# A change to a kernel

A Trainium2 kernel in raw Bass. Each change is traced through the code before it is run; then its result is given, and at the end why.

## The inputs

From the reference program:

~~~python
kernel_name = 'mk_gnn_resnorm_d2_gnn_r8_ce1a88'
~~~

The reference program's inputs, by name, type and shape:

~~~text
x: float32 [6250, 256]
src: int32 [206250]
dst: int32 [206250]
edge_attr_128: float32 [206250, 128]
edge_attr_64: float32 [206250, 64]
L0_gnn_W_message: float32 [320, 256]
L0_gnn_mlp_W0: float32 [256, 256]
L0_gnn_mlp_b0: float32 [256]
L0_gnn_mlp_W1: float32 [256, 256]
L0_gnn_mlp_b1: float32 [256]
L0_gnn_mlp_W2: float32 [256, 256]
L0_gnn_mlp_b2: float32 [256]
L0_gnn_ln_aggr_scale: float32 [256]
L0_gnn_ln_aggr_bias: float32 [256]
L0_gnn_ln_out_scale: float32 [256]
L0_gnn_ln_out_bias: float32 [256]
L1_gnn_w_W: float32 [256, 256]
L1_gnn_w_b: float32 [256]
L1_gnn_ew_W: float32 [128, 256]
L1_gnn_ew_b: float32 [256]
L1_gnn_a_W: float32 [768, 1]
L1_gnn_a_b: float32 [1]
~~~

## The kernel

This version passes the check below. Parts that the changes do not touch are left out, as marked.

~~~python
from contextlib import ExitStack
import concourse.bass as bass
from concourse import mybir
ALU = mybir.AluOpType
ACT = mybir.ActivationFunctionType
F32 = mybir.dt.float32
BF16 = mybir.dt.bfloat16
I32 = mybir.dt.int32
U32 = mybir.dt.uint32
U16 = mybir.dt.uint16
AX = mybir.AxisListType
P = 128
GROUPS = (7, 7, 7, 7, 6)
TURN = len(GROUPS)
CH = sum(GROUPS)
TOFF = tuple(sum(GROUPS[:u]) for u in range(TURN))
L = 16
U = 2
TILES = L * U
EB = 4
SUMS = (5, 5, 5, 4, 4, 4, 4, 4)
HR = 4
SA = sum(SUMS)
NB_SUMS = len(SUMS)
# ... lines 25 to 30 left out
def sizes(n_nodes, n_edges):
# ... lines 32 to 35 left out
    chunks = -(-used // SA)
    block_chunks = (used + blocks) // CH + blocks
    return dict(used=used, tiles=tiles, blocks=blocks, gp=-(-used // P), passes=passes, most_passes=max(chunks * blocks, passes) + 2,
                chunks=chunks, block_chunks=block_chunks, rec_tiles=block_chunks * CH + blocks, sum_tiles=used + SA)
def build(nc, a, n_nodes, n_edges):
# ... lines 41 to 60 left out
    assert RT + CH <= RC * P
# ... lines 62 to 74 left out
    with ExitStack() as top:
        def sb(name, shape, dt=F32, ctx=top):
            return ctx.enter_context(nc.sbuf_tensor(name, shape, dt))
        def sem(name, ctx=top):
            return ctx.enter_context(nc.semaphore(name))
# ... lines 80 to 89 left out
        opened = sem("opened")
        def wait_alone(eng, *waits):
            waits = [(on, eng.to_reg(count)) for on, count in waits]
            eng.wait_ge(opened, 1)
            for on, count in waits:
                eng.wait_ge(on, count)
# ... lines 96 to 99 left out
        def pairs_over(row, many):
            pairs = row.rearrange("p (c w) -> p c w", w=2)
            return pairs.unsqueeze(1).to_broadcast([P, many, row.shape[1] // 2, 2])
# ... lines 103 to 151 left out
        with ExitStack() as ctx:
# ... lines 153 to 220 left out
            idx_in = stage_sem("idx_in")
# ... lines 222 to 249 left out
            def _(sp):
                sp.dma_start(dst_g[:], a["dst_groups"]).then_inc(idx_in, 16)
                sp.dma_start(dst_i[:], a["dst"]).then_inc(idx_in, 16)
                sp.dma_start(hi_i[:], a["src"]).then_inc(idx_in, 16)
                sp.dma_start(src_i[:], a["src"][:, 0:NTA]).then_inc(idx_in, 16)
# ... lines 255 to 257 left out
                for n, name in enumerate(("a_tgt", "a_nbr")):
# ... lines 259 to 279 left out
                for at, line in enumerate((block_i[:, 1:], tile_i, edges_i)):
# ... lines 281 to 301 left out
            def _(pe):
                for j, (g0, many) in enumerate(PIECES):
# ... lines 304 to 307 left out
                    for g in range(many):
# ... lines 309 to 327 left out
            def _(act):
# ... lines 329 to 333 left out
                for j, (g0, many) in enumerate(PIECES):
                    act.wait_ge(counted, j + 1)
                    wide = AT_ONCE * EIGHT
                    whole = banks[j % CELL_BANKS][:, 0:many * wide].rearrange("p (g t c) -> p g t c", g=many, c=EIGHT)
                    for u in range(4):
                        lanes = slice(u * 32, (u + 1) * 32)
                        ins = nc.scalar.copy(cells[lanes, g0:g0 + many, :].rearrange("p g (s c) -> p g s c", c=EIGHT),
# ... lines 341 to 343 left out
            def _(dve):
# ... lines 345 to 387 left out
                dve.wait_ge(idx_in, 4 * 16)
# ... lines 389 to 415 left out
                def pieces(*many):
                    for j in many:
# ... lines 418 to 443 left out
                link(v.tensor_scalar(cnt[:, 0:NB], cnt[:, 0:NB], 1.0 / SA, (SA - 1) / (2.0 * SA), ALU.mult, ALU.add))
# ... lines 445 to 451 left out
                link(v.scalar_tensor_tensor(begin[:, 0:NB], first[:, 0:NB], -float(SA), lo[:], ALU.mult, ALU.add))
# ... lines 453 to 460 left out
                link(v.scalar_tensor_tensor(tile_p[:], pass_n[:], float(SA), tile_p[:], ALU.mult, ALU.add))
# ... lines 462 to 498 left out
                link(v.tensor_scalar(cnt[:, 0:NB], cnt[:, 0:NB], 1.0 / CH, (CH - 1) / (2.0 * CH), ALU.mult, ALU.add))
# ... lines 500 to 506 left out
                link(v.scalar_tensor_tensor(first[:, 0:NB], first[:, 0:NB], float(CH), iota_h[:, 0:NB], ALU.mult, ALU.add))
# ... lines 508 to 527 left out
                link(v.tensor_copy(q_start[:], most[:]))
                link(v.tensor_scalar(over[:], q_cum[:, NS - 1:NS], float(NS), None, ALU.is_gt))
                link(v.tensor_scalar(left[:], cnt_p[:], over[:, 0:1], None, ALU.mult))
                link(v.tensor_scalar(redo[:], over[:], float(NS - 1), 1.0, ALU.mult, ALU.add))
                dve.wait_ge(sums_ready, 1)
                link(v.tensor_copy(block_c[:], banks[2][:, 0:NCK + 1]))
                link(v.tensor_scalar(c_turns[:, 0:1], cum[:, NB - 1:NB], 2.0, None, ALU.max))
                link(v.tensor_scalar(c_turns[:, 1:2], cum[:, NB - 1:NB], 2.0, -1.0, ALU.max, ALU.add))
                link(v.tensor_copy(c_block[:], block_c[:]))
                link(v.scalar_tensor_tensor(c_tile[:], gnum_c[:, 0:NCK + 1], float(CH), block_c[:], ALU.mult, ALU.add))
                link(v.memset(c_go[:, 0:1], 0.0))
                link(v.tensor_tensor(c_go[:, 1:NCK + 1], block_c[:, 1:NCK + 1], block_c[:, 0:NCK], ALU.is_equal))
                link(v.tensor_scalar(c_low[:], c_go[:], 1.0, -LOWEST, ALU.subtract, ALU.mult))
                link(v.tensor_scalar(block_c[:], block_c[:], float(P), float(LAST_ROWS), ALU.mult, ALU.add))
                link(v.tensor_scalar(c_tail[:], block_c[:], float(n_nodes - (P - LAST_ROWS)), None, ALU.min))
        with ExitStack() as ctx:
            rows = sb("rows", [P, SA, W0], F32, ctx)
            hot = [sb(f"hot{u}", [P, max(SUMS), P], F32, ctx) for u in range(HR)]
            picked = [sb(f"picked{j}", [P, max(SUMS)], I32, ctx) for j in range(NB_SUMS)]
            rel = sb("rel", [P, SA], F32, ctx)
            base_cur = sb("base_cur", [P, 1], F32, ctx)
            go = sb("go", [P, 1], F32, ctx)
            feats = sb("feats", [P, 2 * EB * P], F32, ctx)
            unused = sb("unused", [P, EB, D + 2], BF16, ctx)
            r_cur = sb("r_cur", [P, TILES], F32, ctx)
            fold = sb("fold", [P, U, L // 2, NBP], BF16, ctx)
            starts = sb("starts", [P, U, NBP], BF16, ctx)
            not_after = sb("not_after", [P, L, L], BF16, ctx)
            parts = sb("parts", [P, TILES, NBP + L], BF16, ctx)
            HALF = (NBP + L) // 2
            half = sb("half", [P, TILES, HALF], BF16, ctx)
            assert HALF % 2 == 1
            few = sb("few", [P, TILES, HALF // 2 + 1], BF16, ctx)
            hb = sb("hb", [P, TILES, NBP], BF16, ctx)
            rank = sb("rank", [P, TILES], BF16, ctx)
            rank_two = sb("rank_two", [P, TILES, 2], BF16, ctx)
            key_two = sb("key_two", [P, 3, TILES, 2], BF16, ctx)
            r_two = sb("r_two", [P, 3, TILES, 2], BF16, ctx)
            slot = sb("slot", [P, TILES, P], BF16, ctx)
            tagged = sb("tagged", [P, TILES, 3, 2, NBP], BF16, ctx)
            sorted_bf = sb("sorted_bf", [P, 3, N2], BF16, ctx)
            r_rest = sb("r_rest", [P, TILES], F32, ctx)
            out_rows = [sb(f"out_rows{u}", [P, P], F32, ctx) for u in range(U)]
            at_now = [sb(f"at_now{u}", [P, 1], I32, ctx) for u in range(U)]
            x_blk = sb("x_blk", [P, D], F32, ctx)
            s_cur = sb("s_cur", [P, W0], F32, ctx)
            s_t = sb("s_t", [P, (KC + 1) * P], F32, ctx)
            u_n = sb("u_n", [P, D], F32, ctx)
            u2 = sb("u2", [P, D], F32, ctx)
            stats = sb("stats", [P, 6], F32, ctx)
            mv = sb("mv", [P, 2], F32, ctx)
            rstd = sb("rstd", [P, 1], F32, ctx)
            std = sb("std", [P, 1], F32, ctx)
            eps = [sb(f"eps{n}", [P, 1], F32, ctx) for n in range(3)]
            h_t = sb("h_t", [P, KC, P], F32, ctx)
            lifted = s_t[:, 0:KC * P].rearrange("p (c n) -> p c n", c=KC)
            x1_cur = u_n
            x1_t = h_t
            tab = sb("tab", [P, HW], F32, ctx)
            p_cur = sb("p_cur", [P, 1], F32, ctx)
            dve_done = sem("dve_done2", ctx)
            f_in = [sem(f"f_in{k}", ctx) for k in range(2)]
            x_in = [sem(f"x_in{j}", ctx) for j in range(NB_SUMS)]
            e_in = [sem(f"e_in{j}", ctx) for j in range(NB_SUMS)]
            o = {n: sem(n, ctx) for n in (
                "y_ready", "logit_ready", "hb_ready", "tri_ready", "tri_kept", "paired", "looked", "halved", "ranked",
                "slot_ready", "tagged_ready", "sorted", "rows_ready", "at_ready", "summed", "hot_ready",
                "picked_ready", "tot_ready", "base_ready", "rel_ready", "go_ready", "keys_ready", "folded", "packed", "turned", "parts_ready", "seeded", "primed")}
            rows_out = sem("rows_out", ctx)
            nx = {n: sem("n_" + n, ctx) for n in (
                "x", "s", "sps", "st", "agg", "h0", "h0ps", "h0t", "y0", "y1", "y2", "lift0", "lift1",
                "res0", "res1", "res2", "back", "x1", "x1ps", "x1t", "hid", "tab", "tab_out", "x1_out", "dve", "p", "var", "std", "root")}
            block = ctx.enter_context(nc.Block())
            TR, ND, YT = banks[7][:, 0:(KC + 1) * P], banks[7][:, 0:D], banks[7][:, D:2 * D]
            TRI = banks[4][:, 0:N2]
            LOGITS = (banks[0], banks[1], banks[2], banks[3], banks[6])
            RING = [b for many in (5, 4, 5, 4, 5, 4, 5) for b in range(many)]
            assert len(RING) == TILES
            SINCE = [next(n for n in range(1, TILES + 1) if RING[(kk - n) % TILES] == RING[kk]) for kk in range(TILES)]
            def logits_of(kk):
                return LOGITS[RING[kk % TILES]][:, 0:D + 2]
            SORT, TURNED, S_PS = banks[4][:, 0:3 * N2], banks[4][0:N2, 3 * N2:3 * N2 + P], banks[5][:, 0:W0]
            assert 3 * N2 + P <= 512
            Y0, LOG0, SUM0 = 2 * EB, max(n - kk for kk, n in enumerate(SINCE)), NB_SUMS
            STARTS = [sum(SUMS[:j]) for j in range(NB_SUMS)]
            BATCH = [j for j, n in enumerate(SUMS) for _ in range(n)]
            FIRST, LAST = 3, 30
            SUM_AT = [FIRST + s * (LAST - FIRST + 1) // SA for s in range(SA)]
            def count_of(eng):
                return eng.value_load(passes[0:1, 0:1], min_val=EP, max_val=NPM - 1)
            def block_at(eng, p):
                return eng.value_load(block_i[:, bass.ds(p, 1)], min_val=0, max_val=NB)
            def tile_at(eng, p):
                return eng.value_load(tile_i[:, bass.ds(p, 1)], min_val=0, max_val=USED)
            def edges_at(eng, p):
                return eng.value_load(edges_i[:, bass.ds(p, 1)], min_val=0, max_val=EP + 1)
            @block.sync
            def _(sp):
                def load_x(p):
                    sp.wait_ge(nx["x1"], p)
                    d = block_at(sp, p)
                    sp.dma_start(x_blk[:], a["x"][bass.ds(d * P, P), :]).then_inc(nx["x"], 16)
                n = count_of(sp)
                with passes_of(sp, 0, n) as p:
                    e = edges_at(sp, p)
                    t0 = tile_at(sp, p)
                    for c in range(TILES // EB):
                        sp.wait_ge(o["y_ready"], p * TILES + (c * EB - EB + Y0))
                        sp.dma_start(feats[:, c % 2 * EB * P:(c % 2 + 1) * EB * P],
                                     a["edge128"][:, bass.ds(e * (TILES * P) + c * EB * P, EB * P)]).then_inc(f_in[c % 2], 16)
                        j, at = c, STARTS[c]
                        sp.wait_ge(o["summed"], p * NB_SUMS + (j + 1))
                        sp.dma_start(rows[:, at:at + SUMS[j], D:W0], a["edge64"][:, bass.ds(t0 + at, SUMS[j]), :]).then_inc(e_in[j], 16)
                        if c == 0:
                            load_x(p)
                load_x(n)
                wait_alone(sp, (nx["tab_out"], n * 16 + 16))
            @block.gpsimd
            def _(pool):
                p_ = nc.gpsimd
                def write(p, u):
                    wait_alone(pool, (o["rows_ready"], p * U + (u + 1)), (o["at_ready"], p * U + (u + 1)), (rows_out, p * (U * 16) + u * 16))
                    pool.indirect_dma_start(out=recs, out_offset=bass.IndirectOffsetOnAxis(ap=at_now[u][0:N2, :].bitcast(U32), axis=0),
                                            in_=out_rows[u][0:N2, :], in_offset=None).then_inc(rows_out, 16)
                def gathers(p, *batches):
                    for j in batches:
                        wait_alone(pool, (o["picked_ready"], p * NB_SUMS + (j + 1)), (o["summed"], p * NB_SUMS + (j + 1)))
                        for s in range(SUMS[j]):
                            pool.indirect_dma_start(
                                out=rows[:, STARTS[j] + s, 0:D], out_offset=None, in_=a["x"],
                                in_offset=bass.IndirectOffsetOnAxis(ap=picked[j][:, s:s + 1].bitcast(U32), axis=0),
                            ).then_inc(x_in[j], 16)
                for u in range(U):
                    p_.memset(out_rows[u][:], 0.0).then_inc(o["rows_ready"], 1)
                n = count_of(pool)
                with passes_of(pool, 0, n) as p:
                    gathers(p, 0)
                    write(p, 0)
                    gathers(p, 1, 2)
                    write(p, 1)
                    gathers(p, 3, 4, 5, 6, 7)
                for m in range(2):
                    for u in range(U):
                        write(n + m, u)
                pool.wait_ge(rows_out, n * (U * 16) + 2 * U * 16)
            @block.tensor
            def _(pe):
                mm = nc.tensor.matmul
                def edge(p, kk):
                    c = kk // EB
                    if kk % EB == 0:
                        pe.wait_ge(f_in[c % 2], p * (TILES // EB // 2 * 16) + (c // 2 + 1) * 16)
                    if kk % 2 == 0:
                        pe.wait_ge(o["seeded"], p * TILES + (kk + 2))
                    y = logits_of(kk)
                    f0 = kk % (2 * EB)
                    mm(y, feats[:, f0 * P:(f0 + 1) * P], w_edge[:], start=False, stop=True, skip_group_check=True
                       ).then_inc(o["y_ready"], 1)
                def add_rows(p, kk):
                    for s in range(SA):
                        if SUM_AT[s] != kk:
                            continue
                        j = BATCH[s]
                        if s == 0:
                            pe.wait_ge(nx["s"], p + 1)
                        if s == STARTS[j]:
                            size = SUMS[j] * 16
                            pe.wait_ge(x_in[j], p * size + size)
                            pe.wait_ge(e_in[j], p * 16 + 16)
                            pe.wait_ge(o["hot_ready"], p * NB_SUMS + (j + 1))
                        ins = mm(S_PS, hot[j % HR][:, s - STARTS[j], :], rows[:, s, :], start=(s == 0), stop=(s == SA - 1),
                                 skip_group_check=True)
                        if s == STARTS[j] + SUMS[j] - 1:
                            ins.then_inc(o["summed"], 1)
                def triangle(p):
                    pe.wait_ge(o["tot_ready"], p + 1)
                    pe.wait_ge(o["packed"], p * U + 1)
                    for n in range(2):
                        ins = mm(TRI, below_bf[:], fold[:, :, n, :], start=(n == 0), stop=(n == 1))
                    ins.then_inc(o["tri_ready"], 1)
                def sort(w, u, tiles, last=False):
                    if tiles[0] == 0:
                        if u == 0:
                            pe.wait_ge(o["slot_ready"], w * 4 + 4)
                            pe.wait_ge(o["tagged_ready"], w + 1)
                        pe.wait_ge(o["rows_ready"], w * U + (u + U))
                        if u == 1 and not last:
                            pe.wait_ge(o["tri_kept"], w + 1)
                    for t in tiles:
                        at = u * L + t
                        ins = mm(SORT, slot[:, at, :], tagged[:, at, :, :, :].rearrange("p n f b -> p (n f b)"), start=(t == 0),
                                 stop=(t == L - 1), skip_group_check=True)
                    if tiles[-1] == L - 1:
                        ins.then_inc(o["sorted"], 1)
                def turn_rows(w, u):
                    pe.wait_ge(o["packed"], w * U + (u + 1))
                    for n in range(3):
                        ins = mm(TURNED, sorted_bf[:, n, :], ident_bf[:], start=(n == 0), stop=(n == 2), skip_group_check=True)
                    ins.then_inc(o["turned"], 1)
                def turn_s(d):
                    pe.wait_ge(nx["s"], d + 1)
                    for c in range(KC):
                        nc.tensor.transpose(TR[:, c * P:(c + 1) * P], s_cur[:, c * P:(c + 1) * P], ident[:])
                    nc.tensor.transpose(TR[0:DE0, KC * P:(KC + 1) * P], s_cur[:, D:W0], ident[:]).then_inc(nx["sps"], 1)
                def messages(d):
                    pe.wait_ge(nx["st"], d + 1)
                    for c in range(KC):
                        mm(ND[:, 0:D], s_t[:, c * P:(c + 1) * P], w_msg[:, c, :], start=(c == 0), stop=False)
                    mm(ND[:, 0:D], s_t[0:DE0, KC * P:(KC + 1) * P], w_msg[0:DE0, KC, :], start=False,
                       stop=True).then_inc(nx["agg"], 1)
                def turn(out, src, done):
# ... lines 739 to 766 left out
                def body(p):
                    for kk in range(TILES):
                        edge(p, kk)
                        add_rows(p, kk)
                        for u, first in enumerate((4, 12)):
# ... lines 772 to 798 left out
            def _(act):
                s = nc.scalar
                AHEAD = 3
                def seed(p, kk):
                    act.wait_ge(o["logit_ready"], p * TILES + (kk - SINCE[kk % TILES] + 1 + LOG0))
# ... lines 804 to 815 left out
                def pick(p, j, tile):
                    if not isinstance(p, int):
                        act.wait_ge(o["summed"], p * NB_SUMS + (j + 1))
                    s.copy(picked[j][:, 0:SUMS[j]], src_i[:, bass.ds(tile + STARTS[j], SUMS[j])]).then_inc(o["picked_ready"], 1)
                SUM_KK = [SUM_AT[at] for at in STARTS]
                pick_at = {(SUM_KK[j + 1] + 2 if j + 1 < NB_SUMS else TILES - 1): j for j in range(NB_SUMS)}
# ... lines 822 to 885 left out
                for j in range(NB_SUMS):
# ... lines 887 to 914 left out
            def _(dve):
# ... lines 916 to 925 left out
                def totals(p, n):
                    many = L // 2 >> n
                    if n == 0:
                        wait_alone(dve, (o["hb_ready"], p + 1))
                        by_group = hb[:].rearrange("p (u t) b -> p u t b", u=U)
                        low, high = by_group[:, :, 0:many, :], by_group[:, :, many:L, :]
                    else:
                        wait_alone(dve, (o["folded"], p * 2 + n))
                        low, high = fold[:, :, 0:many, :], fold[:, :, many:2 * many, :]
                    v.tensor_tensor(fold[:, :, 0:many, :], low, high, ALU.add).then_inc(o["folded" if n < 2 else "tot_ready"], 1)
# ... lines 936 to 976 left out
                def split_logits(w, at):
                    wait_alone(dve, (o["logit_ready"], w * TILES + LOG0))
# ... lines 979 to 990 left out
                def edge(p, kk):
                    dve.wait_ge(o["y_ready"], p * TILES + (kk + 1 + Y0))
                    v.scalar_tensor_tensor(unused[:, kk % EB, :], logits_of(kk), 0.0, a_relu[:], ALU.max, ALU.mult,
# ... lines 994 to 996 left out
                def local(p, tile):
                    wait_alone(dve, (o["base_ready"], p + 1))
                    v.tensor_scalar(rel[:], dst_f[:, bass.ds(tile, SA)], base_cur[:, 0:1], None, ALU.subtract
# ... lines 1000 to 1003 left out
                def one_hot(p, j):
                    if not isinstance(p, int):
                        dve.wait_ge(o["summed"], p * NB_SUMS + (j - HR + 1 + SUM0))
                    shape = [P, SUMS[j], P]
                    at = STARTS[j]
                    v.tensor_tensor(hot[j % HR][:, 0:SUMS[j], :], iota[:].unsqueeze(1).to_broadcast(shape),
                                    rel[:, at:at + SUMS[j]].unsqueeze(2).to_broadcast(shape), ALU.is_equal).then_inc(o["hot_ready"], 1)
                def take_sums(p):
                    dve.wait_ge(o["summed"], p * NB_SUMS + (NB_SUMS + SUM0))
# ... lines 1013 to 1077 left out
                SUM_KK = [SUM_AT[s] for s in STARTS]
                hot_at = {SUM_KK[j - 2] + 1: j for j in range(2, NB_SUMS)}
# ... lines 1080 to 1126 left out
                dve.sem_inc(o["y_ready"], Y0)
                dve.sem_inc(o["logit_ready"], LOG0)
                dve.sem_inc(o["summed"], SUM0)
# ... lines 1130 to 1135 left out
                for n, e in enumerate((LN_EPS, LN_EPS, RES_EPS)):
# ... lines 1137 to 1217 left out
                    step(v.tensor_tensor(mine[:], upto[:, :, 1:L + 1].rearrange("p b t -> p t b"), hb[:], ALU.mult))
                    step(v.tensor_reduce(rank[:], mine[:], AX.X, ALU.add))
                    cells = [P, L, NB]
                    step(v.tensor_reduce(key_now[:], key[:, :, tiles].rearrange("p n t -> p t n"), AX.X, ALU.add))
                    step(v.tensor_tensor(tagged[:, :, 0, 0:NB], hb[:], key_now[:].unsqueeze(2).to_broadcast(cells), ALU.mult))
                    step(v.tensor_tensor(tagged[:, :, 1, 0:NB], hb[:], r_all[:, bass.ds(g * L + TILES, L)].unsqueeze(2).to_broadcast(cells),
                                         ALU.mult))
                    assert count[0] == NG_STEPS
                def q_now(g):
                    return dve.value_load(q_start[0:1, bass.ds(g, 1)], min_val=0, max_val=NS * (L + 1))
                def again(q):
                    wait_alone(dve, (sorted_ready, q + 1))
                    v.tensor_tensor(slot[:], iota_one[:].unsqueeze(1).to_broadcast([P, L, P]),
                                    rank[:].unsqueeze(2).to_broadcast([P, L, P]), ALU.is_equal).then_inc(slot_ready, 1)
                    wait_alone(dve, (slot_ready, q * 2 + 1))
                    v.tensor_scalar(rank[:], rank[:], -float(P), None, ALU.add).then_inc(slot_ready, 1)
                    wait_alone(dve, (slot_ready, q * 2 + 2))
                dve.sem_inc(sorted_ready, 1)
                dve.sem_inc(rows_ready, 1)
                redone(dve, group, again)
            @block.tensor
            def _(pe):
                mm = nc.tensor.matmul
                def group(g):
                    pe.wait_ge(found, g + 1)
                    for t in range(L):
                        ins = mm(TRI, below_bf[:], hb[:, t, :], start=(t == 0), stop=(t == L - 1))
                    ins.then_inc(tri_ready, 1)
                def again(q):
                    pe.wait_ge(slot_ready, q * 2 + 1)
                    pe.wait_ge(rows_ready, q + 1)
                    for t in range(L):
                        ins = mm(SORT, tagged[:, t, :, :].rearrange("p f b -> p (f b)"), slot[:, t, :], start=(t == 0),
                                 stop=(t == L - 1))
                    ins.then_inc(sorted_ready, 1)
                redone(pe, group, again)
            @block.scalar
            def _(act):
                s = nc.scalar
                def again(q):
                    act.wait_ge(sorted_ready, q + 2)
                    act.wait_ge(sent, q + 1)
                    s.copy(out_rows[0:N2, :], SORT).then_inc(rows_ready, 1)
                redone(act, lambda g: None, again)
            @block.gpsimd
            def _(pool):
                p = nc.gpsimd
                def group(g):
                    lo = pool.value_load(q_start[0:1, bass.ds(g, 1)], min_val=0, max_val=NS * (L + 1))
                    p.tensor_copy(rel[:], at_rel[:, bass.ds(g, 1)]).then_inc(place_step, 1)
                    p.tensor_copy(rem[:], left[:, bass.ds(g, 1)]).then_inc(place_step, 1)
                    wait_alone(pool, (place_step, g * 2 + lo * 6 + 2))
                def again(q, g):
                    def step(n, ins):
                        ins.then_inc(place_step, 1)
                        wait_alone(pool, (place_step, g * 2 + q * 6 + (2 + n)))
                    step(1, p.tensor_scalar(any_left[:], rem[:], 0.0, None, ALU.is_gt))
                    step(2, p.tensor_tensor(at_f[:], rel[:], any_left[:], ALU.mult))
                    step(3, p.tensor_tensor(at_f[:], at_f[:], dump[:], ALU.add))
                    step(4, p.tensor_scalar(rem[:], rem[:], -float(P), None, ALU.add))
                    step(5, p.tensor_scalar(rel[:], rel[:], float(P), None, ALU.add))
                    step(6, p.tensor_copy(at_now[:], at_f[:]))
                    wait_alone(pool, (rows_ready, q + 2))
                    pool.indirect_dma_start(out=recs, out_offset=bass.IndirectOffsetOnAxis(ap=at_now[0:N2, :].bitcast(U32), axis=0),
                                            in_=out_rows[0:N2, :], in_offset=None).then_inc(again_out, 16)
                    wait_alone(pool, (again_out, q * 16 + 16))
                    pool.sem_inc(sent, 1)
                pool.sem_inc(sent, 1)
                n = pool.value_load(redo[0:1, 0:1], min_val=1, max_val=NS)
                with pool.Fori(0, n) as g:
                    lo = pool.value_load(q_start[0:1, bass.ds(g, 1)], min_val=0, max_val=NS * (L + 1))
                    hi = pool.value_load(q_end[0:1, bass.ds(g, 1)], min_val=1, max_val=NS * (L + 1))
                    group(g)
                    with pool.Fori(lo, hi) as q:
                        again(q, g)
        mid.close()
        with ExitStack() as ctx:
            code_i = sb("code_i", [P, RC * P], I32, ctx)
            lane_f = sb("lane_f", [P, RC * P], F32, ctx)
            nbr_all = sb("nbr_all", [P, RC * P], I32, ctx)
            r_at = sb("r_at", [P, RC * P], F32, ctx)
            staged = sb("staged", [P, 2, RC, P], F32, ctx)
            nbr = sb("nbr", [P, CH, HW], F32, ctx)
            nbr_idx = [sb(f"nbr_idx{u}", [P, GROUPS[u]], I32, ctx) for u in range(TURN)]
            logit = [sb(f"logit{u}", [P, GROUPS[u]], F32, ctx) for u in range(TURN)]
            off = sb("off", [P, CH, P], BF16, ctx)
            iota_bf = sb("iota_bf", [P, P], BF16, ctx)
            w = sb("w", [P, CH, P], F32, ctx)
            m_diag = [sb(f"m_diag{u}", [P, P], F32, ctx) for u in range(2)]
            m_old = sb("m_old", [P, 1], F32, ctx)
            p_here = sb("p_here", [P, 1], F32, ctx)
            best = [sb(f"best{u}", [P, 1], F32, ctx) for u in range(TURN)]
            m_new = [sb(f"m_new{u}", [P, 1], F32, ctx) for u in range(TURN)]
            m_rest = [sb(f"m_rest{u}", [P, 1], F32, ctx) for u in range(TURN)]
            decay = [sb(f"decay{u}", [P, 1], F32, ctx) for u in range(TURN)]
            o_cur = sb("o_cur", [P, HW], F32, ctx)
            inv = sb("inv", [P, 1], F32, ctx)
            y_cur = sb("y_cur", [P, D], F32, ctx)
            x1_cur = sb("x1_cur", [P, D], F32, ctx)
            stats = sb("stats_f", [P, 6], F32, ctx)
            mv = sb("mv_f", [P, 2], F32, ctx)
            std = sb("std_f", [P, 1], F32, ctx)
            rstd = sb("rstd_f", [P, 1], F32, ctx)
            eps = sb("eps_f", [P, 1], F32, ctx)
            out_cur = sb("out_cur", [P, D], F32, ctx)
            T_PS, M_PS, O_PS = pairs[0:2], banks[4:6], banks[6:8]
            PIECE = min(4, RC)
            recs_in = [[sem(f"recs_in{n}{k}", ctx) for k in range(2)] for n in range(2)]
            split = sem("split", ctx)
            decoded = sem("decoded", ctx)
            flipped = sem("flipped", ctx)
            CHUNKS = [(0, 0, PIECE), (1, 0, PIECE)] + [(n, c, min(4, RC - c)) for n in range(2) for c in range(PIECE, RC, 4)]
            idx_in = [sem(f"idx_in{u}", ctx) for u in range(TURN)]
            nbr_in = [sem(f"nbr_in{u}", ctx) for u in range(TURN)]
            def sems(name):
                return [sem(f"{name}{u}", ctx) for u in range(TURN)]
            summed = sems("weighted")
            logit_ready = sems("lg_ready")
            x_ready = sems("x_ready")
            turned = sems("turned")
            max_steps = sems("max_steps")
            m_row = sems("m_row")
            decay_ready = sems("decay_ready")
            below_ready = sems("below_ready")
            w_ready = sems("w_ready")
            added = sems("added")
            begun = sem("begun", ctx)
            bent = sem("bent_f", ctx)
            x1_in = sem("x1_in", ctx)
            x1_used = sem("x1_used", ctx)
            var_ready = sem("var_ready", ctx)
            std_ready = sem("std_ready", ctx)
            res_ready = sem("res_ready", ctx)
            tail_out = sem("tail_out", ctx)
            rows_done = sem("rows_done", ctx)
            block = ctx.enter_context(nc.Block())
            BEST, NEW, REST, DIAG = (4, 1), (4, 2), (4, 3), (4, 4)
            def back(i, u, n):
                return (i, u - n) if u >= n else (i - 1, u - n + TURN)
            def wait_group(eng, sems, i, u, n=0, step=(1, 1)):
                i, u = back(i, u, n)
                eng.wait_ge(sems[u], i * step[0] + step[1])
            def count_of(eng):
                return eng.value_load(c_turns[0:1, 0:1], min_val=2, max_val=NCK)
            def turns(eng, step):
                n = count_of(eng)
                last = eng.value_load(c_turns[0:1, 1:2], min_val=1, max_val=NCK)
                for u in range(TURN):
                    step(0, u, first=min(u, 2), ends=0)
                with passes_of(eng, 1, n) as i:
                    for u in range(TURN):
                        step(i, u, first=2, ends=0)
                for u in range(2):
                    step(last, TURN + u, first=2, ends=u + 1)
                return last
            def block_of(eng, i):
                return eng.value_load(c_block[0:1, bass.ds(i, 1)], min_val=0, max_val=NB)
            def tile_of(eng, i):
                return eng.value_load(c_tile[0:1, bass.ds(i, 1)], min_val=0, max_val=RT)
            def group(u):
                return slice(TOFF[u], TOFF[u] + GROUPS[u])
            @block.sync
            def _(sp):
                for k, (c0, c1) in enumerate(((0, PIECE), (PIECE, RC))):
                    for n in range(2):
                        whole = recs[n * SPAN:(n + 1) * SPAN, :].rearrange("(c p w) o -> p c (w o)", p=P, w=P)
                        sp.dma_start(staged[:, n, c0:c1, :], whole[:, c0:c1, :]).then_inc(recs_in[n][k], 16)
                sp.wait_ge(decoded, 1)
                n = count_of(sp)
                last = sp.value_load(c_turns[0:1, 1:2], min_val=1, max_val=NCK)
                def load_idx(i):
                    t = tile_of(sp, i)
                    for u in range(TURN):
                        wait_alone(sp, (nbr_in[u], i * (GROUPS[u] * 16)))
                        sp.dma_start(nbr_idx[u][:], nbr_all[:, bass.ds(t + TOFF[u], GROUPS[u])]).then_inc(idx_in[u], 16)
                def load_x1(i):
                    d = block_of(sp, i)
                    if not isinstance(i, int):
                        wait_alone(sp, (x1_used, i))
                    sp.dma_start(x1_cur[:], x1_rows[bass.ds(d * P, P), :]).then_inc(x1_in, 16)
                def store(i):
                    d = sp.value_load(c_block[0:1, bass.ds(i, 1)], min_val=0, max_val=NB - 1)
                    tail = sp.value_load(c_tail[0:1, bass.ds(i, 1)], min_val=0, max_val=n_nodes - (P - LAST_ROWS))
                    wait_alone(sp, (res_ready, i + 1), (rows_done, i * 16))
                    if LAST_ROWS < P:
                        sp.dma_start(a["out"][bass.ds(tail, P - LAST_ROWS), :], out_cur[LAST_ROWS:P, :]).then_inc(tail_out, 16)
                        wait_alone(sp, (tail_out, i * 16 + 16))
                    sp.dma_start(a["out"][bass.ds(d * P, LAST_ROWS), :], out_cur[0:LAST_ROWS, :]).then_inc(rows_done, 16)
                load_idx(1)
                load_x1(0)
                with passes_of(sp, 1, n) as i:
                    load_idx(i + 1)
                    load_x1(i)
                    store(i - 1)
                store(last)
                wait_alone(sp, (rows_done, n * 16))
                for u in range(TURN):
# ... lines 1415 to 1425 stand in the diff
                            ).then_inc(nbr_in[u], 16)
            @block.tensor
            def _(pe):
                mm = nc.tensor.matmul
                def row(i, u):
                    wait_group(pe, max_steps, i, u, step=DIAG)
                    mm(M_PS[u % 2][:, 0:P], ones[:], m_diag[u % 2][:], start=True, stop=True).then_inc(m_row[u], 1)
                def turn(i, u, first):
                    wait_group(pe, x_ready, i, u)
                    if first >= 2:
                        wait_group(pe, max_steps, i, u, 2 if u else 1, BEST)
                    for k in range(GROUPS[u]):
                        ins = nc.tensor.transpose(T_PS[u % 2][:, k * P:(k + 1) * P], w[:, TOFF[u] + k, :], ident[:])
                    ins.then_inc(turned[u], 1)
                def weigh(i, u, first):
                    wait_group(pe, w_ready, i, u)
                    if first >= 2:
                        wait_group(pe, added, i, u, 2 if u else 1)
                    for k in range(GROUPS[u]):
                        ins = mm(O_PS[u % 2][:, 0:HW], w[:, TOFF[u] + k, :], nbr[:, TOFF[u] + k, :], start=(k == 0),
                                 stop=(k == GROUPS[u] - 1))
                    ins.then_inc(summed[u], 1)
                def step(i, u, first, ends):
                    if first >= 1 and ends < 2:
                        row(*back(i, u, 1))
                    if not ends:
                        turn(i, u, 2 if not isinstance(i, int) else u)
                    if first >= 1 and ends < 2:
                        bi, bu = back(i, u, 1)
                        weigh(bi, bu, 2 if not isinstance(i, int) else bu)
                for j, (n, c, many) in enumerate(CHUNKS):
                    pe.wait_ge(recs_in[n][0 if c == 0 else 1], 16)
                    if j >= 8:
                        pe.wait_ge(split, j - 7)
                    for k in range(many):
                        ins = nc.tensor.transpose(banks[j % 8][:, k * P:(k + 1) * P], staged[:, n, c + k, :], ident[:])
                    ins.then_inc(flipped, 1)
                pe.wait_ge(split, len(CHUNKS))
                turns(pe, step)
            @block.scalar
            def _(act):
                s = nc.scalar
                def place_logits(i, u):
                    wait_group(act, logit_ready, i, u)
                    act.wait_ge(summed[u], i)
                    for k in range(GROUPS[u]):
                        ins = s.activation(w[:, TOFF[u] + k, :], off[:, TOFF[u] + k, :], ACT.Identity,
                                           bias=logit[u][:, k:k + 1])
                    ins.then_inc(x_ready[u], 1)
                def decays(i, u):
                    wait_group(act, max_steps, i, u, step=NEW)
                    former = m_new[u - 1] if u else m_old
                    s.activation(decay[u][:], m_new[u][:], ACT.Exp, scale=-1.0, bias=former[:, 0:1]).then_inc(decay_ready[u], 1)
                def weights(i, u):
                    wait_group(act, below_ready, i, u)
                    s.activation(w[:, group(u), :], w[:, group(u), :], ACT.Exp).then_inc(w_ready[u], 1)
                def deviation(i):
                    act.wait_ge(var_ready, i + 1)
                    s.activation(std[:], mv[:, 1:2], ACT.Sqrt, bias=eps[:, 0:1]).then_inc(std_ready, 1)
                def step(i, u, first, ends):
                    if not ends:
                        place_logits(i, u)
                    if first >= 1 and ends < 2:
                        decays(*back(i, u, 1))
                        weights(*back(i, u, 1))
                    if u == 3 and not isinstance(i, int):
                        deviation(i - 1)
                last = turns(act, step)
                deviation(last)
            @block.vector
            def _(dve):
                v = nc.vector
                v.memset(m_new[TURN - 1][:], LOWEST)
                v.memset(o_cur[:], 0.0)
                v.memset(eps[:], RES_EPS)
                v.tensor_copy(iota_bf[:], iota_one[:])
                for j, (n, c, many) in enumerate(CHUNKS):
                    dve.wait_ge(flipped, j + 1)
                    v.tensor_copy((code_i, r_at)[n][:, c * P:(c + many) * P], banks[j % 8][:, 0:many * P]).then_inc(split, 1)
                    if j == 0:
                        dve.wait_ge(split, 1)
                        for u in range(TURN):
                            v.tensor_scalar(nbr_idx[u][:], code_i[:, group(u)], DST - 1, None, ALU.bitwise_and).then_inc(idx_in[u], 16)
                dve.wait_ge(split, len(CHUNKS))
# ... lines 1510 to 1515 left out
                def begin(i):
# ... lines 1517 to 1521 left out
                    v.scalar_tensor_tensor(m_old[:], m_new[TURN - 1][:], go, low, ALU.mult, ALU.add).then_inc(begun, 1)
                    v.tensor_copy(p_here[:], p_all[:, bass.ds(d, 1)]).then_inc(begun, 1)
                    wait_alone(dve, (begun, i * 2 + 2))
                def mask(i, u, t):
                    dve.wait_ge(x_ready[u], i)
                    for k in range(GROUPS[u]):
                        v.tensor_scalar(off[:, TOFF[u] + k, :], iota_bf[:], lane_f[:, bass.ds(t + (TOFF[u] + k), 1)], MASKED,
                                        ALU.not_equal, ALU.mult)
                def logits(i, u, t):
                    dve.wait_ge(nbr_in[u], (i + 1) * (GROUPS[u] * 16))
                    v.tensor_tensor(logit[u][:], r_at[:, bass.ds(t + TOFF[u], GROUPS[u])],
                                    nbr[:, group(u), D], ALU.add).then_inc(logit_ready[u], 1)
                def maximum(i, u):
                    wait_group(dve, turned, i, u)
                    v.tensor_reduce(best[u][:], T_PS[u % 2][:, 0:GROUPS[u] * P], AX.X, ALU.max).then_inc(max_steps[u], 1)
# ... lines 1537 to 1544 left out
                def below(i, u):
                    wait_group(dve, m_row, i, u)
                    here = w[:, group(u), :]
                    v.tensor_tensor(here, here, M_PS[u % 2][:, 0:P].unsqueeze(1).to_broadcast([P, GROUPS[u], P]),
                                    ALU.subtract).then_inc(below_ready[u], 1)
                def add(i, u, first):
                    wait_group(dve, summed, i, u)
# ... lines 1552 to 1560 left out
                def scale(i):
                    wait_group(dve, added, i, TURN - 1)
# ... lines 1563 to 1615 left out
    ins = dict(
        x=np.pad(f["x"], ((0, none + P - n_nodes), (0, 0))),
        src=lanes(f["src"]),
        dst=lanes(f["dst"]),
        dst_groups=tiles.reshape(P, z["gp"], P),
        edge64=np.ascontiguousarray(e64.reshape(z["sum_tiles"], P, -1).transpose(1, 0, 2)),
# ... lines 1622 to 1634 left out
        ins[n] = f[f"L0_gnn_ln_{n}"].reshape(1, -1)
# ... lines 1636 to 1649 left out
~~~

## The check

Each version is built for the chip and then run in the instruction-level simulator with its race detector on. The run must end, and the outputs must be finite and agree with the reference within bounds. A version can fail by a data race, a semaphore race, a deadlock, NaN or inf, wrong values, a read of memory that it has not written, or a refusal by the build. The simulator fills memory that was never written with NaN and refuses most reads of bytes that still belong to an earlier tile.

## Change 1, to the kernel above

~~~diff
--- before.py
+++ after.py
@@ -1415,11 +1415,18 @@
                     wait_alone(sp, (idx_in[u], n * 16 + 16))
             @block.gpsimd
             def _(pool):
+                IN_FLIGHT = 2
                 n = count_of(pool)
                 with passes_of(pool, 0, n) as i:
                     for u in range(TURN):
                         for k in range(GROUPS[u]):
-                            wait_alone(pool, (idx_in[u], i * 16 + 16), (summed[u], i))
+                            if k == 0:
+                                wait_alone(pool, (idx_in[u], i * 16 + 16), (summed[u], i))
+                            if k >= IN_FLIGHT:
+                                wait_alone(pool, (nbr_in[u], i * (GROUPS[u] * 16) + (k - IN_FLIGHT + 1) * 16))
+                            elif u:
+                                many = GROUPS[u - 1]
+                                wait_alone(pool, (nbr_in[u - 1], i * (many * 16) + (many + k - IN_FLIGHT + 1) * 16))
                             pool.indirect_dma_start(
                                 out=nbr[:, TOFF[u] + k, :], out_offset=None, in_=nodetab,
                                 in_offset=bass.IndirectOffsetOnAxis(ap=nbr_idx[u][:, k:k + 1].bitcast(U32), axis=0),
~~~

### Trace

1. The diff has one hunk, in the Pool program of the last stage.
 - `IN_FLIGHT = 2` is a new Python constant.
 - The wait on `idx_in[u]` at `i * 16 + 16` and `summed[u]` at `i` moves from every k to k == 0.
 - For k >= 2 a new wait on `nbr_in[u]` at `i * (GROUPS[u] * 16) + (k - 1) * 16`.
 - For k in {0, 1} and u > 0 a new wait on `nbr_in[u - 1]` at `i * (many * 16) + (many + k - 1) * 16`.
 - The gather into `nbr[:, TOFF[u] + k, :]` and its `.then_inc(nbr_in[u], 16)` are unchanged.

2. Moved wait. Does a gather with k > 0 lose protection? The operands `idx_in[u]` and `summed[u]` and their counts never depended on k. Pool's sequencer passes the k == 0 wait before it issues any later gather of that group, and both semaphores only rise. At i=0 the values are 16 and 0; at i=1 they are 32 and 1; at i=n-1 they are n*16 and n-1. Index data (`nbr_idx[u]`) and the freed `nbr` group are therefore guarded for all k. The next index load waits with `wait_alone(sp, (nbr_in[u], i * (GROUPS[u] * 16)))`, a full-group count, so nothing overwrites `nbr_idx[u]` early. This closes.

3. Can a new wait hang? At k the own-group target is k-1 gathers, and k have been issued: i=0, u=0, k=2 asks 16 with 32 coming; k=6 asks 80 with 96 coming. Across groups, u=1, k=0 asks `nbr_in[0]` for (7+0-1)*16 = 96 of 112, and k=1 asks 112. After the six-tile group u=4, u=0 of the next trip has no cross wait. At i=3, u=4, k=5: 3*96 + 4*16 = 352, issued by then 3*96 + 80 = 368. Every target is covered by gathers already issued, whose own waits have passed, so no cycle arises.

4. Memory. Each gather writes its own tile of `nbr`, at `TOFF[u] + k`, from 0 to 33 of CH = 34. No two gathers of one trip overlap. The reader `logits` waits for `(i + 1) * (GROUPS[u] * 16)`, the full total. That total is met only when all of the group's gathers have landed, so a data race does not follow from the new waits, and the values are unchanged.

5. Which increments can meet a new wait? Take i=0, u=0. Gather 0 and gather 1 are issued with no wait between them, since for k=1 and u=0 neither new branch applies. Both carry `.then_inc(nbr_in[u], 16)` on `nbr_in[0]`. Before gather 2 Pool waits for `nbr_in[0] >= 16`. Both gathers can still be in flight, so the value 16 may come from gather 0, from gather 1, or from some engines of each.

6. Does the shared Pool queue order those completions? The Trainium skill, on DMA, says the engines a transfer uses finish independently, each posting its own +1, and that with two DMAs in flight on one semaphore a wait for the earlier one's count can be met by the later one's engine completions. It asks for one semaphore per in-flight slot. Issue order on Pool thus does not decide which increment satisfies 16. The question stays open as a fault: no printed line orders gather 1's increment after the wait.

7. The other trips behave likewise. At k=3 the wait is for 32; gather 2 was issued once 16 was seen, so gathers 0, 1 and 2 may all be partly outstanding, and any two can supply 32. At k=6 the target is 80 with six gathers issued. At u=1, k=0, `nbr_in[0] >= 96` is asked with all seven issued, again partial. Only the k=1 cross wait (112, the whole group) is unambiguous. For i=1 the base 112 is already complete, since `load_idx` waited for it before the index load behind `idx_in`; the partial waits repeat above it, e.g. 128 at k=2.

8. Comparison with other counts: the printed `x_in[j]` consumer waits for the full `p * size + size`, `again_out` is waited for after each scatter, `rows_out` is waited for in full before the next scatter, and `f_in` has two semaphores for its two halves. Those waits each demand every increment issued so far on their semaphore. The new `nbr_in` waits are the first printed ones that sit below an already issued total of DMAs in flight together.

9. Legality: the targets are arithmetic in i handed to `eng.to_reg` through `wait_alone`, the form already used. Register pressure inside that helper cannot be settled from the printed lines, and nothing points to a refusal.

10. Weighing: steps 2, 3 and 4 close. The fault is the wait `nbr_in[0] >= 16` before gather 2 on the first trip, which either of two unordered DMA increments can meet. It is present in the structure on every schedule, although the data remain right because the consumer waits for the full count. The race detector should report a semaphore race there. The remaining doubt is whether it treats gathers from one Pool queue as completing in order.

Verdict before the run: it fails with a semaphore race (chance of passing: 13 in 100).

### Result

The version failed with a semaphore race.

~~~text
SemaphoreRace: Pool (I-3762) waits for semaphore $190 nbr_in0 >= 16, which can be met by Pool (I-3751) (incremented it to 16) and also by Pool (I-3754) (incremented it to 32): on hardware the wait may pass after either.
~~~

## Trying a fix

Step 5 found it: I-3762 is the wait before gather 2, I-3751 and I-3754 are gathers 0 and 1, reaching 16 and 32 on `nbr_in0`. Each new wait must count every gather issued on its semaphore; waiting once per pair does that without new semaphores.

~~~diff
--- before.py
+++ after.py
@@ -1423,9 +1423,9 @@
                             if k == 0:
                                 wait_alone(pool, (idx_in[u], i * 16 + 16), (summed[u], i))
-                            if k >= IN_FLIGHT:
-                                wait_alone(pool, (nbr_in[u], i * (GROUPS[u] * 16) + (k - IN_FLIGHT + 1) * 16))
-                            elif u:
+                            if k and k % IN_FLIGHT == 0:
+                                wait_alone(pool, (nbr_in[u], i * (GROUPS[u] * 16) + k * 16))
+                            elif u and k == 0:
                                 many = GROUPS[u - 1]
-                                wait_alone(pool, (nbr_in[u - 1], i * (many * 16) + (many + k - IN_FLIGHT + 1) * 16))
+                                wait_alone(pool, (nbr_in[u - 1], i * (many * 16) + many * 16))
                             pool.indirect_dma_start(
                                 out=nbr[:, TOFF[u] + k, :], out_offset=None, in_=nodetab,
~~~

At k = 2, 4 and 6 the target is k * 16 above the trip's base, exactly the total issued; at k = 0 of a later group it is the former group's full total. Later increments follow the wait on Pool. Within a trip at most two gathers remain in flight. No target exceeds what was issued, so no deadlock follows. Consumer waits and memory are unchanged. What remains is a fault hidden behind this one, which nothing printed suggests. Chance of passing: 95 in 100.

The patched version passed the check.

The run confirms that the patched version is free of the race and finishes with right values; it was not run on a chip. The patch cures the fault and keeps the bound of two inside a trip. It gives up refilling: both gathers of a pair must land before the next is issued. "Each new wait must count every gather issued" is too strong, since an uncounted increment ordered after the counted ones is safe. Between trips the bound is still not enforced.

## Why change 1 failed

For DMAs in flight on one semaphore, a wait for at least a count is safe from an increment it does not count only if that increment is ordered after the wait or after the increments it does count. The DMA page of the Trainium skill says that the engines of a DMA finish independently and that nothing orders DMAs across engines, so the increments of two gathers in flight have no such order. Before the change Pool did not wait on `nbr_in[u]`, and `logits` and `load_idx` asked for full group totals.

On a chip the early pass would only loosen the bound of two gathers in flight. `logits` still waits for `(i + 1) * (GROUPS[u] * 16)`, and `load_idx` for the full group before it rewrites `nbr_idx[u]`, so the data stay right by the code. This is not run.

The trace in hindsight. Steps 5 and 6 decided it, and they hold.

The result settles step 10's doubt for such a wait: the checker does not take the increments of two gathers in flight on one Pool queue and one semaphore as ordered. It also settles step 9's doubt about a refusal, since the version was built and reached the race detector. Step 4's claim that the data stay right under the partial waits rests on printed waits; the failing version gave no values to compare. The cross-group waits of step 7 were not reached by the message. The patched version asks for full totals there too, so its pass does not test them as they first stood.

To carry over. When a change limits DMAs in flight by waiting for part of the count on a semaphore they share, compare each wait's target with the total that may be issued on it before the wait passes. If the total is higher, and an increment that the wait does not count is ordered neither after the wait nor after the counted ones, different increments can meet the wait, even though consumers that wait for the full count stay safe.
